# A change to a kernel

A Trainium2 kernel in Tile. Each change is traced through the code before it is run; then its result is given, and at the end why.

## The inputs

From the reference program:

~~~python
kernel_name = 'mk_gps_d4_gnn_r16_1f8160'
~~~

The reference program's inputs, by name, type and shape:

~~~text
x: float32 [3125, 256]
src: int32 [50000]
dst: int32 [50000]
edge_weight: float32 [50000]
L0_gnn_W: float32 [256, 256]
L0_gnn_att_src: float32 [4, 64]
L0_gnn_att_dst: float32 [4, 64]
L0_gnn_bias: float32 [256]
L0_gnn_gamma: float32 [256]
L0_gnn_beta: float32 [256]
L0_mix_w_qkv: float32 [256, 768]
L0_mix_b_qkv: float32 [768]
L0_mix_kln_g: float32 [32]
L0_mix_kln_b: float32 [32]
L0_mix_vln_g: float32 [32]
L0_mix_vln_b: float32 [32]
L0_mix_w1: float32 [256, 256]
L0_mix_b1: float32 [256]
L0_mix_w2: float32 [256, 256]
L0_mix_b2: float32 [256]
L0_ffn_gate_w: float32 [256, 8]
L0_ffn_gate_b: float32 [8]
L0_ffn_W1: float32 [8, 256, 512]
L0_ffn_b1: float32 [8, 512]
L0_ffn_W2: float32 [8, 512, 256]
L0_ffn_b2: float32 [8, 256]
L1_gnn_c1_w1: float32 [256, 256]
L1_gnn_c1_b1: float32 [256]
L1_gnn_c1_w2: float32 [256, 256]
L1_gnn_c1_b2: float32 [256]
L1_gnn_c1_g: float32 [256]
L1_gnn_c1_b: float32 [256]
L1_gnn_bn1_g: float32 [256]
L1_gnn_bn1_b: float32 [256]
L1_gnn_c2_w1: float32 [256, 256]
L1_gnn_c2_b1: float32 [256]
L1_gnn_c2_w2: float32 [256, 256]
L1_gnn_c2_b2: float32 [256]
L1_gnn_c2_g: float32 [256]
L1_gnn_c2_b: float32 [256]
L1_gnn_bn2_g: float32 [256]
L1_gnn_bn2_b: float32 [256]
L1_mix_W_qkv: float32 [256, 384]
L1_mix_W_out: float32 [128, 256]
L1_mix_b_out: float32 [256]
L1_ffn_Wg: float32 [256, 8]
L1_ffn_bg: float32 [8]
L1_ffn_bias: float32 [8]
L1_ffn_W1: float32 [8, 256, 512]
L1_ffn_b1: float32 [8, 512]
L1_ffn_W2: float32 [8, 512, 256]
L1_ffn_b2: float32 [8, 256]
L2_gnn_W: float32 [256, 256]
L2_gnn_att_src: float32 [8, 32]
L2_gnn_att_dst: float32 [8, 32]
L2_gnn_bias: float32 [256]
L2_gnn_gamma: float32 [256]
L2_gnn_beta: float32 [256]
L2_mix_W_qkv: float32 [256, 768]
L2_mix_b_qkv: float32 [768]
L2_mix_W_out: float32 [256, 256]
L2_mix_b_out: float32 [256]
L2_ffn_attention_mask: float32 [8, 1, 1, 256]
L2_ffn_wr: float32 [256, 1]
L2_ffn_br: float32 [1]
L2_ffn_w1: float32 [256, 1024]
L2_ffn_b1: float32 [1024]
L2_ffn_w2: float32 [1024, 256]
L2_ffn_b2: float32 [256]
L3_gnn_W1: float32 [256, 512]
L3_gnn_b1: float32 [512]
L3_gnn_W2: float32 [512, 512]
L3_gnn_b2: float32 [512]
L3_gnn_W3: float32 [512, 256]
L3_gnn_b3: float32 [256]
L3_mix_wq: float32 [256, 256]
L3_mix_wk: float32 [256, 256]
L3_mix_wv: float32 [256, 256]
L3_mix_wo: float32 [256, 256]
L3_mix_bo: float32 [256]
L3_mix_ln_k_g: float32 [64]
L3_mix_ln_k_b: float32 [64]
L3_mix_ln_v_g: float32 [64]
L3_mix_ln_v_b: float32 [64]
L3_ffn_Wr: float32 [256, 8]
L3_ffn_br: float32 [8]
L3_ffn_ln_g: float32 [8, 256]
L3_ffn_ln_b: float32 [8, 256]
L3_ffn_W1: float32 [8, 256, 1024]
L3_ffn_b1: float32 [8, 1024]
L3_ffn_W2: float32 [8, 1024, 256]
L3_ffn_b2: float32 [8, 256]
~~~

## The kernel

This version passes the check below. Parts that the changes do not touch are left out, as marked.

~~~python
import math
from contextlib import ExitStack
import concourse.bass as bass
import concourse.tile as tile
from concourse import bass_isa, mybir
from concourse._compat import with_exitstack
from concourse.masks import make_identity
F32 = mybir.dt.float32
BF16 = mybir.dt.bfloat16
I32 = mybir.dt.int32
F32R = mybir.dt.float32r
AF = mybir.ActivationFunctionType
ALU = mybir.AluOpType
AX = mybir.AxisListType
ET = mybir.EngineType
PSUM = bass.MemoryType.PSUM
DRAM = bass.MemoryType.DRAM
P = 128
N = 3125
D = 256
NB = 25
NP = NB * P
# ... lines 23 to 27 left out
NS = 416
G = 4
NE = 8
ES = 56
DX = D + 4
# ... lines 33 to 36 left out
QS = NS // 4
RS = 16
NR = 40
# ... lines 40 to 48 left out
def bc(ap, shape):
    idx, full = [], []
    own = list(ap.shape)
    for n in shape:
        if n is None:
            idx.append(slice(None))
            full.append(own.pop(0))
        else:
            idx.append(None)
            full.append(n)
    assert not own
    return ap[tuple(idx)].to_broadcast(full)
class Net:
    def __init__(self, ctx, tc, a, out):
# ... lines 63 to 65 left out
        self.dram = ctx.enter_context(tc.tile_pool(name="dram", bufs=1, space=DRAM))
# ... lines 67 to 71 left out
        self.row = c.tile([P, 1], F32, name="row")
        nc.gpsimd.iota(self.row, pattern=[[0, 1]], base=0, channel_multiplier=1,
                       allow_small_or_imprecise_dtypes=True)
        self.before = c.tile([P, P], F32, name="before")
        nc.vector.tensor_scalar(self.before, self.cols, self.row, None, op0=ALU.is_lt)
        self.earlier = c.tile([P, P], F32, name="earlier")
        nc.vector.tensor_scalar(self.earlier, self.cols, self.row, None, op0=ALU.is_gt)
        self.real = c.tile([P, 1], F32, name="real")
        nc.vector.tensor_scalar(self.real, self.row, float(LAST), None, op0=ALU.is_lt)
# ... lines 81 to 87 left out
        self.ones = c.tile([P, P], F32, name="ones")
# ... lines 89 to 93 left out
        self.sent = self.dram.tile([NE * NP, DX], F32, name="sent")
# ... lines 95 to 103 left out
    def pool(self, name, bufs, space=None, side=None):
        more = {} if space is None else dict(space=space)
        return self.tc.tile_pool(name=name, bufs=bufs, side=side, reuse_waits="tile", **more)
# ... lines 107 to 116 left out
    def rows(self, pool, name):
# ... lines 118 to 120 left out
        self.nc.sync.dma_start(t, bass.AP(tensor=w.tensor, offset=w.offset, ap=[[0, P], [1, n]]))
        return t
    def edges(self):
        nc, tc, c = self.nc, self.tc, self.ec
        self.src = c.tile([P, NS], I32, name="src")
        self.dl = c.tile([P, NS], F32, name="dl")
        self.ew = c.tile([P, NS], F32, name="ew")
        self.blk = c.tile([1, NS], I32, name="blk")
        self.gathers = c.tile([1, 1], I32, name="gathers")
        self.counted = self.dram.tile([NP, NB * P], BF16, name="counted")
# ... lines 131 to 135 left out
        self.links = self.rc.tile([NE, 2, NS], F32, name="links")
        self.islast = self.rc.tile([P, NS], BF16, name="islast")
        self.listed = listed = self.dram.tile([NC * P, 4], F32, name="listed")
        with self.pool("edge", 1, side="right") as p:
            dst = p.tile([EP, EC], I32, name="dst")
            nc.sync.dma_start(dst, self.a["dst"])
            nxt = p.tile([EP, EC], I32, name="nxt")
# ... lines 143 to 146 left out
            srcs = p.tile([EP, EC], I32, name="srcs")
# ... lines 148 to 165 left out
            nc.vector.tensor_tensor(nf, rec[:, :, 1], nf, ALU.is_gt)
            nc.vector.tensor_reduce(bad[:EP], nf, axis=AX.X, op=ALU.add)
            badi = p.tile([1, 1], I32, name="badi")
            with self.pool("bad_ps", 1, PSUM) as ps:
                q = ps.tile([P, 1], F32, name="q")
                nc.tensor.matmul(q[0:1], bad, self.ones[:, 0:1], start=True, stop=True)
# ... lines 172 to 174 left out
            with tc.If(unsorted > 0):
                half = self.dram.tile([E, 4], F32, name="half")
                self.sort_by(rec, P, "low", half)
                with self.pool("again", 1) as ap:
# ... lines 179 to 185 stand in the diff
            lv = listed.rearrange("(c e) f -> c (e f)", e=P)
            nc.sync.dma_start(fl[:, 0, :], lv[:, 1:2].rearrange("c o -> o c"))
# ... lines 188 to 193 stand in the diff
            sf = p.tile([1, 2, NC + 1], F32, name="sf")
            nc.vector.tensor_copy(sf[:, 1, :NC], fli[:, 0, :])
            nc.vector.memset(sf[:, 1, NC:], 0.0)
            nc.vector.memset(sf[:, 0, 0:1], 0.0)
            k = p.tile([1, NC], F32, name="k")
            nc.vector.tensor_tensor(k, fli[:, 1, :], fli[:, 0, :], ALU.subtract)
# ... lines 200 to 204 left out
            for i in range(2):
                nc.tensor.matmul(sb[:, i, :NC + 1], self.ones[0:1, :n], sf[:, i, :], start=True, stop=True)
# ... lines 207 to 220 left out
            chunk = p.tile([n, 4], I32, name="chunk")
# ... lines 222 to 225 left out
            nc.vector.tensor_tensor(b, t, sfb[:, 0, :], ALU.subtract)
            nc.vector.tensor_tensor(b, b, sfb[:, 1, :], ALU.add)
            nc.vector.tensor_scalar(b, b, float(NB - 1), None, op0=ALU.min)
            low = p.tile([n, 4], F32, name="low")
            nc.vector.tensor_scalar(low, t, sb[:, 0, NC:NC + 1], FAR, op0=ALU.is_ge, op1=ALU.mult)
            nc.vector.scalar_tensor_tensor(low, b, float(P), low, op0=ALU.mult, op1=ALU.add)
            got = p.tile([n, 4, 4 * P], F32, name="got")
            for i in range(4):
                nc.gpsimd.indirect_dma_start(out=got[:, i, :], out_offset=None, in_=lv,
                                             in_offset=bass.IndirectOffsetOnAxis(ap=chunk[:, i:i + 1], axis=0))
            rows = p.tile([n, 3, 4, P], F32, name="rows")
            gv = got.rearrange("n i (e f) -> n i e f", f=4)
            for i in range(4):
                nc.vector.tensor_scalar(rows[:, 1, i, :], gv[:, i, :, 1], low[:, i:i + 1], float(P),
                                        op0=ALU.subtract, op1=ALU.min)
            nc.vector.tensor_scalar(rows[:, 1], rows[:, 1], -1.0, None, op0=ALU.max)
            nc.scalar.copy(rows[:, 0], gv[:, :, :, 0])
            nc.scalar.copy(rows[:, 2], gv[:, :, :, 2])
            trb = p.tile([n, 4, P], BF16, name="trb")
            nc.vector.tensor_copy(trb, rows[:, 1])
            nc.sync.dma_start(self.dl_rows.rearrange("(k t) e -> t k e", k=4), trb)
            si = p.tile([n, 4, P], I32, name="si")
            nc.vector.tensor_copy(si, rows[:, 0])
            for to, op, by in ((self.lo_rows, ALU.bitwise_and, 127), (self.hi_rows, ALU.logical_shift_right, 7),
                               (self.lo2_rows, ALU.bitwise_and, 255), (self.hi2_rows, ALU.logical_shift_right, 8)):
                ti = p.tile([n, 4, P], I32, name="ti", bufs=2)
# ... lines 252 to 255 left out
            for j, out in enumerate((self.src, self.dl, self.ew)):
                q = ps.tile([P, NS], F32, name="tr", bufs=2)
                for i in range(4):
                    nc.tensor.transpose(q[:, i * n:(i + 1) * n], rows[:, j, i, :], self.ident[:n, :n])
# ... lines 260 to 264 left out
            self.runs(ps, rows[:, 1], b)
    def runs(self, ps, dl, b):
        nc, tc, n = self.nc, self.tc, QS
        with self.pool("run", 1, side="right") as p:
            reset, pen = (self.marks[:, i] for i in range(2))
            later, earlier = (self.sides[:, i] for i in range(2))
            before = p.tile([n, 4, P], F32, name="before")
            nc.vector.tensor_scalar(before, dl, 0.0, None, op0=ALU.is_lt)
            after = p.tile([n, 4, P], F32, name="after")
# ... lines 274 to 324 left out
    def sort_by(self, rec, nk, what, to):
        nc, tc = self.nc, self.tc
        with self.pool("so", 1) as p, self.pool("so2", 2) as p2, \
# ... lines 328 to 341 left out
            after = p.tile([P, P], F32, name="after")
# ... lines 343 to 428 left out
    def feat(self, q, xT, s, n, w, f0, more=()):
# ... lines 430 to 433 left out
    def norm_group(self, p, ps, b, keep_xn=False, each=None, turn=True):
# ... lines 435 to 447 left out
        if each is not None:
            each(p, ps, b, xn)
    def norm_x(self, ps=None, **how):
        with self.pool("ln", 2) as p, ExitStack() as own:
            if ps is None:
# ... lines 453 to 458 left out
    def gather(self, out, table, t):
        self.nc.gpsimd.indirect_dma_start(
            out=out, out_offset=None, in_=table,
            in_offset=bass.IndirectOffsetOnAxis(ap=self.src[:, t:t + 1], axis=0))
    def one_hot(self, pool, g, cols=None, **more):
        oh = pool.tile([P, G, P], F32, name="oh", **more)
        self.nc.vector.tensor_tensor(oh, bc(self.dl[:, g * G:(g + 1) * G], [None, None, P]),
                                     bc(self.cols if cols is None else cols, [None, G, None]), ALU.is_equal)
# ... lines 467 to 469 left out
    def kept(self, pool, kept, g, n, dtype, name, **more):
        oh = pool.tile([P, n, P], dtype, name=name, **more)
        self.nc.sync.dma_start(oh.rearrange("p j d -> p (j d)"), kept[g * P:(g + 1) * P])
        return oh
    def add_to(self, agg, t, q, w):
        at = agg.rearrange("p t w -> p (t w)")[:, bass.ds(self.block_of(t, ET.DVE) * w, w)]
# ... lines 476 to 479 left out
    def gather_sum(self, pool, ps, table, w, agg, weighted=False, ahead=7, steps=None, again=False):
# ... lines 481 to 483 left out
        for g in range(NS // G):
# ... lines 485 to 492 left out
            elif weighted:
# ... lines 494 to 504 left out
            if steps is not None:
                with self.tc.issue_after(self.summed.ins):
                    next(steps, None)
        self.add_group(agg, g, sums.pop(g))
    def sum_group(self, ps, oh, msg, w):
        n = 512 // w or 1
        out = []
        for j in range(G):
            if j % n == 0:
                q = ps.tile([P, 512], F32, name="g", bufs=4)
            r = q[:, (j % n) * w:(j % n + 1) * w]
# ... lines 516 to 522 stand in the diff
        M = nh * H
        lo, hi = ((self.lo_rows, self.hi_rows), (self.lo2_rows, self.hi2_rows))[kk - 1]
        rows = self.dram.tile([H, NS, P], F32, name=f"terms{H}")
        BG, LG = 1, 2
        tab = self.dram.tile([NP, H], F32, name=f"tab{H}")
        nc.sync.dma_start(tab.rearrange("(t p) h -> p t h", p=P), al)
        with self.pool("st", 1) as p, self.pool("st2", 2) as p2, \
# ... lines 530 to 534 left out
            for k in range(kk):
                n = (NB - k + kk - 1) // kk
                nc.vector.tensor_copy(rest[:, k, :n, :], al[:, k::kk, :])
            rf = rest.rearrange("p k n h -> p k (n h)")
            for i in range(3):
                nc.vector.tensor_copy(t3[:, :, i, :], rf)
                if i < 2:
                    nc.vector.tensor_tensor(rf, rf, t3[:, :, i, :], ALU.subtract)
# ... lines 543 to 545 left out
            nc.vector.tensor_scalar(far[:, 1], dl, float(P), LOW, op0=ALU.is_ge, op1=ALU.mult)
            nc.vector.tensor_tensor(far[:, 0], far[:, 0], far[:, 1], ALU.add)
            own = p.tile([P, 1], I32, name="own")
            nc.gpsimd.iota(own, pattern=[[0, 1]], base=0, channel_multiplier=1)
            for t in range(3 * QS, NS):
                self.gather(ase[:, t, :], tab, t)
# ... lines 552 to 554 left out
            head = p.tile([P, 1], F32, name="head")
            nc.vector.scalar_tensor_tensor(head, mine, -float(H), self.row, op0=ALU.mult, op1=ALU.add)
            pick = p.tile([P, H], F32, name="pick")
            nc.vector.tensor_scalar(pick, self.cols[:, :H], head, None, op0=ALU.is_equal)
            which = p.tile([P, 2], F32, name="which")
            for k in range(kk):
                nc.vector.tensor_scalar(which[:, k:k + 1], self.row, float(k * P), None, op0=ALU.add)
            wides = {}
            def wide(rows, g, n, name):
# ... lines 564 to 570 stand in the diff
                lw, hw = wide(lo, g, P, "lw"), wide(hi, g, M, "hw")
                oh = p2.tile([P, kk, G * P], BF16, name="ohl")
                for k in range(kk):
                    nc.vector.tensor_scalar(oh[:, k, :], lw, which[:, k:k + 1], None, op0=ALU.is_equal)
                q = ps.tile([P, G * P], F32, name="q1")
# ... lines 576 to 580 left out
            def select(g, hw, q):
# ... lines 582 to 589 left out
                if g % BG == BG - 1:
                    s, n = g // BG * BG * G, (g % BG + 1) * G
                    nc.scalar.dma_start(rows[:, s:s + n].rearrange("h t e -> h (t e)"), self._out[:, :n * P])
# ... lines 593 to 601 left out
            def scan(i):
                v = p.tile([QS, H, P], F32, name=f"v{i}")
                part = ase[:, i * QS:(i + 1) * QS, :]
                if i < 3:
                    nc.sync.dma_start(v, rows[:, i * QS:(i + 1) * QS].rearrange("h t e -> t h e"))
# ... lines 607 to 632 left out
            held = {}
            ng = 3 * QS // G
            for g in range(ng + 1):
                if g < ng:
# ... lines 637 to 642 stand in the diff
                        scan(i)
                if g == (ng - 12 if H > 4 else ng):
                    with tc.issue_after(picked.ins):
                        scan(3)
# ... lines 647 to 660 left out
            for i in range(4):
                v = vals[i]
                for h0 in range(0, H, 4):
# ... lines 664 to 669 left out
                    nc.scalar.copy(mxe[:, i * QS:(i + 1) * QS, h0:h0 + 4],
                                   q[:, :4 * QS].rearrange("p (h t) -> p t h", h=4))
    def gat_weights(self, pool, pre, H):
        nc = self.nc
        w = pool.tile([P, 2, D + 2 * H], F32, name=pre + "W")
        nc.sync.dma_start(w[:, :, :D], self.a[pre + "W"].rearrange("(k p) f -> p k f", p=P))
        att = [self.rows(pool, pre + "att_src"), self.rows(pool, pre + "att_dst")]
        bias = pool.tile([3, D + 2 * H], BF16, name="bias")
        nc.vector.memset(bias[:, D:], 0.0)
        nc.sync.dma_start(bias[:, :D], self.split3(pool, self.a[pre + "bias"], D, pre + "bias_3d"))
        for s in range(2):
            pr = pool.tile([P, 2, D], F32, name="pr", bufs=1)
            nc.vector.tensor_tensor(pr, w[:, :, :D], bc(att[s], [None, 2, None]), ALU.mult)
            nc.vector.tensor_reduce(w[:, :, D + s * H:D + (s + 1) * H], pr.rearrange("p t (h c) -> p t h c", h=H),
                                    axis=AX.X, op=ALU.add)
        return w, bias
    def gat_head(self, pool, ps, pre, H, weights, al, room=None):
        nc = self.nc
        w, bias = weights
        htab = self.dram.tile([NP, D], F32, name=pre + "htab")
        for b in range(0, NB, BB):
            to = pool.tile([P, BB, D], F32, name="xl", bufs=2) if room is None else room[:, b:b + BB, :D]
            for t in range(b, b + BB):
# ... lines 693 to 695 left out
                    nc.tensor.matmul(q, self.xT[:, k, t * P:(t + 1) * P], w[:, k, :], start=False, stop=(k == 1))
                nc.scalar.copy(to[:, t - b, :], q[:, :D])
                nc.vector.tensor_copy(al[:, :, t, :], q[:, D:].rearrange("p (s h) -> p s h", s=2))
            nc.sync.dma_start(htab[b * P:(b + BB) * P].rearrange("(t p) f -> p t f", p=P), to)
            if room is not None:
                nc.gpsimd.memset(room[:, b:b + BB, :], 0.0)
        return htab
    def gat(self, pool, pre, H, tiny, side, deg=None, after=None, during=None, head=None):
        nc, tc = self.nc, self.tc
        C = D // H
        W = D + 2 * H + 1
        agg = pool.tile([P, NB, W], F32, name="agg")
        al, htab = head or (pool.tile([P, 2, NB, H], F32, name="al"), None)
        both = pool.tile([P, NS, 2, H], F32, name="ase")
        if head is None:
            with self.pool("head", 1) as hp, self.pool("gat_ps", 3, PSUM) as ps:
                htab = self.gat_head(hp, ps, pre, H, self.gat_weights(hp, pre, H), al, agg)
        dm3 = pool.tile([P, NB, 2, H, 3], BF16, name="dm3")
        with self.pool("once", 1) as op:
            left = op.tile([P, NB, 2, H], F32, name="left")
            nc.vector.tensor_copy(left, al.rearrange("p s t h -> p t s h"))
            for i in range(3):
# ... lines 718 to 724 stand in the diff
        dmf = dm3.rearrange("p t s h k -> p (t s h k)")
        Z = 2
        ng = NS // G
        state = {}
        heads = agg[:, :, :D].rearrange("p t (h c) -> p t h c", h=H)
        with ExitStack() as own:
            steps = side(own)
# ... lines 732 to 734 left out
            pdt = [ps.tile([P, per, Z * G, 2, H, 3], F32, name=f"pd{i}") for i in range(2 // per)]
            pds = [t[:, i] for t in pdt for i in range(per)]
            room = 5 - len(pdt)
            def terms(k):
                t0, n = k * Z * G, Z * G
                dr = pool.tile([P, n, P], BF16, name="dr", bufs=1)
                rows = self.dl_rows[t0:t0 + n]
                self.paced = nc.sync.dma_start(dr, bass.AP(tensor=rows.tensor, offset=rows.offset,
                                                           ap=[[0, P], [P, n], [1, P]]))
                ohT = pool.tile([P, n, P], BF16, name="ohT", bufs=1)
                nc.vector.tensor_scalar(ohT, dr, self.row, None, op0=ALU.is_equal)
                pd = pds[k % 2]
                rows = pool.tile([P, n, 6 * H], BF16, name="stage")
                for j in range(n):
                    at = self.block_of(t0 + j, ET.Activation) * (6 * H)
                    nc.scalar.copy(rows[:, j, :], dmf[:, bass.ds(at, 6 * H)])
                state["pd", k] = pd, ohT, rows
            def look(k, i):
                pd, ohT, rows = state["pd", k]
                for j in range(i * G, (i + 1) * G):
                    nc.tensor.matmul(pd[:, j].rearrange("p s h k -> p (s h k)"), ohT[:, j, :], rows[:, j, :],
                                     start=True, stop=True)
            def weights(k):
# ... lines 758 to 761 left out
                mine = both[:, t0:t0 + n]
# ... lines 763 to 767 left out
                nc.vector.tensor_tensor(z, zs[:, :, 0, :], zs[:, :, 1, :], ALU.subtract)
# ... lines 769 to 776 left out
            def scale(g):
# ... lines 778 to 782 left out
                nc.vector.tensor_tensor(msg[:, :, D + H:D + 2 * H], both[:, g * G:(g + 1) * G, 1, :],
# ... lines 784 to 797 left out
            weights(0)
# ... lines 799 to 801 left out
            for g in range(ng + 1):
                if g < ng:
                    fetch(g)
                    k = g // Z
                    if g % Z == 0:
                        if k + 1 < ng // Z:
                            weights(k + 1)
                        if k + 2 < ng // Z:
                            terms(k + 2)
                    if k + 2 < ng // Z:
                        look(k + 2, g % Z)
                    scale(g)
                    sums(g)
                if g:
# ... lines 816 to 823 stand in the diff
        slots = 4 if H > 4 else 2
        own = room[:, :slots * BB * D].rearrange("p (k t f) -> p k t f", k=slots, f=D)
        at = slots * BB * D
        m, part, ws = (room[:, at + i * NB * H:at + (i + 1) * NB * H].rearrange("p (t h) -> p t h", h=H)
                       for i in range(3))
# ... lines 829 to 831 left out
        nc.sync.dma_start(gamma, bass.AP(tensor=g.tensor, offset=g.offset, ap=[[0, P], [1, D]]))
        if deg is not None:
            nc.vector.tensor_copy(deg, agg[:, :, D + 2 * H])
        nc.vector.tensor_scalar(none, agg[:, :, D + 2 * H], 1.0, -1.0, op0=ALU.min, op1=ALU.add)
        nc.vector.tensor_tensor(m, al[:, 0], bc(none, [None, None, H]), ALU.mult)
        nc.vector.tensor_tensor(m, agg[:, :, D + H:D + 2 * H], m, ALU.subtract)
        nc.vector.tensor_tensor(m, m, al[:, 1], ALU.add)
        nc.vector.scalar_tensor_tensor(m, m, 0.2, m, op0=ALU.mult, op1=ALU.max)
        nc.vector.tensor_tensor(ws, al[:, 0], al[:, 1], ALU.add)
        nc.vector.scalar_tensor_tensor(ws, ws, 0.2, ws, op0=ALU.mult, op1=ALU.max)
        nc.vector.tensor_tensor(ws, ws, m, ALU.subtract)
        nc.scalar.activation(ws, ws, AF.Exp)
        if tiny:
            nc.vector.scalar_tensor_tensor(part, agg[:, :, D:D + H], tiny, ws, op0=ALU.add, op1=ALU.add)
# ... lines 846 to 849 left out
        self.gat_end(pool, agg, heads, htab, H, own, part, ws, gamma, after)
    def gat_end(self, pool, agg, heads, htab, H, rooms, part, ws, gamma, after):
        nc = self.nc
        C = D // H
        then, between = after() if after is not None else (None, None)
        between = between or (lambda: None)
        for b in range(0, NB, BB):
            s = slice(b, b + BB)
            own = rooms[:, b // BB % rooms.shape[1]]
            nc.sync.dma_start(own, htab[b * P:(b + BB) * P].rearrange("(t p) f -> p t f", p=P))
            oh = own.rearrange("p t (h c) -> p t h c", h=H)
            few = BB if H == 4 else 2
            for t in range(few):
                for h in range(H):
                    nc.scalar.mul(oh[:, t, h, :], oh[:, t, h, :], ws[:, b + t, h:h + 1])
            if few < BB:
                nc.vector.tensor_tensor(oh[:, few:], oh[:, few:], bc(ws[:, b + few:b + BB], [None, None, None, C]),
# ... lines 867 to 871 left out
            mv, rs = self.stats(pool, lambda i: agg[:, b + i, :D], BB, "gat")
# ... lines 873 to 881 left out
            if then is not None:
                then(b)
    def add_rows(self, pool, *names):
        nc = self.nc
        s = self.rows(pool, names[0])
        for n in names[1:]:
            nc.vector.tensor_add(s, s, self.rows(pool, n))
# ... lines 889 to 924 left out
    def key_values(self, mw, mp, ps, w, bias, gb, hc, bd, nb=BB, apart=False):
        nc = self.nc
        ng = 512 // hc
# ... lines 928 to 932 left out
        if bias is not None:
            kv = mp.tile([P, nb, 512], F32, name="kv")
            left = kv[0:1, 0, :]
# ... lines 936 to 996 left out
        nc.vector.tensor_scalar(nbv, bv, float(N), None, op0=ALU.mult)
# ... lines 998 to 1015 left out
        pre = "L0_mix_"
# ... lines 1017 to 1055 left out
        pre = "L1_mix_"
# ... lines 1057 to 1102 left out
        pre = "L2_mix_"
# ... lines 1104 to 1215 left out
        pre = "L3_mix_"
# ... lines 1217 to 1244 left out
    def mixture(self, whole, mark, pre, names, kind, gate, gate_b, H, act, twice=False, affine=None):
# ... lines 1246 to 1252 left out
        run = p.tile([P, NE], F32, name="run")
# ... lines 1254 to 1257 left out
        has = {}
        def begin(own, ps=None):
            r1 = own.enter_context(self.pool("ro", 1, side="right"))
            r = own.enter_context(self.pool("ro2", 2, side="right"))
            few = ps
            if ps is None:
                few = own.enter_context(self.pool("ro_ps", 1, PSUM))
# ... lines 1265 to 1273 left out
        def route(b):
            r1, r, few, ps, xs, wg, bg, group = has["now"]
            mv, rs = self.stats(r, lambda i: self.x[:, b + i, :], BB, "ln")
            q = few.tile([P, 512], F32, name="mm")[:, :BB * NE].rearrange("p (i e) -> p i e", e=NE)
            rows = xs[:, b:b + BB, :D]
# ... lines 1279 to 1290 left out
            if twice:
                mv, rs = self.stats(r, lambda i: xn[:, i, :], BB, "l2")
                for i in range(BB):
                    self.normed(rows[:, i, :], xn[:, i, :], mv, rs, i)
            lg = r.tile([P, BB, NE], F32, name="lg")
# ... lines 1296 to 1308 left out
            q = few.tile([P, 512], F32, name="mm" if few is ps else "rk")[:, :2 * BB * NE].rearrange(
                "p (k i e) -> p k i e", k=2, e=NE)
            selr = sel.rearrange("p i e -> p (i e)")
            nc.tensor.matmul(q[:, 0].rearrange("p i e -> p (i e)"), self.earlier, selr, start=True, stop=True)
            nc.tensor.matmul(q[:, 1].rearrange("p i e -> p (i e)"), self.ones, selr, start=True, stop=True)
            pos = r.tile([P, BB, NE], F32, name="pos")
            for i in range(BB):
                nc.vector.tensor_tensor(pos[:, i, :], q[:, 0, i, :], run, ALU.add)
                nc.vector.tensor_tensor(run, run, q[:, 1, i, :], ALU.add)
# ... lines 1318 to 1322 left out
            both = r.tile([P, BB], F32, name="both")
            nc.vector.tensor_reduce(both, pos, axis=AX.X, op=ALU.add)
            nc.vector.tensor_tensor(at[:, :, 0], both, last, ALU.subtract)
            nc.vector.tensor_copy(at[:, :, 1], last)
            nc.vector.tensor_scalar(ids[:, b:b + BB, :], at, -1.0, None, op0=ALU.add)
            nc.vector.tensor_scalar(xs[:, b:b + BB, D + 2:], at, float(mark), None, op0=ALU.add)
            nc.vector.tensor_tensor(pos, pos, bc(last, [None, None, NE]), ALU.is_equal)
            nc.vector.tensor_tensor(pos, pos, c, ALU.mult)
            nc.vector.tensor_reduce(cw[:, b:b + BB, 1], pos, axis=AX.X, op=ALU.add)
            nc.vector.tensor_tensor(c, c, pos, ALU.subtract)
            nc.vector.tensor_reduce(cw[:, b:b + BB, 0], c, axis=AX.X, op=ALU.add)
            for i in range(BB):
                n = LAST if b + i == NB - 1 else P
                for k in range(2):
                    s = nc.gpsimd.indirect_dma_start(
                        out=self.sent,
                        out_offset=bass.IndirectOffsetOnAxis(ap=ids[:n, b + i, k:k + 1], axis=0),
                        in_=xs[:n, b + i, :], in_offset=None)
                    if b + i + k:
                        tc.declare_no_dep(s.ins, group=group, reason="every row has a place of its own")
                    tc.add_to_no_dep_group(group, s.ins)
        def rest():
            wp = whole.enter_context(self.pool("ew", 1))
            w2 = wp.tile([P, NE, nh * D], F32, name="w2")
            for e in range(NE):
# ... lines 1348 to 1351 left out
            with self.pool("own_ps", 1, PSUM) as few:
                ni = p.tile([P, NE], I32, name="ni")
                nc.vector.tensor_scalar(ni, run, 127.0, None, op0=ALU.add)
                nc.vector.tensor_scalar(ni, ni, 7, None, op0=ALU.logical_shift_right)
                nf = p.tile([P, NE], F32, name="nf")
                nc.vector.tensor_copy(nf, ni)
                zero = p.tile([P, NE], F32, name="zero")
                nc.vector.memset(zero, 0.0)
                st = p.tile([P, NE], F32, name="st")
                nc.vector.tensor_tensor_scan(st, nf, zero, 0.0, ALU.add, ALU.add)
                nc.vector.tensor_sub(st, st, nf)
                sl = p.tile([1, ES], F32, name="sl")
                nc.gpsimd.iota(sl, pattern=[[1, ES]], base=0, channel_multiplier=0,
                               allow_small_or_imprecise_dtypes=True)
                ex = p.tile([1, ES], F32, name="exf")
                nc.vector.memset(ex, 0.0)
                st0 = p.tile([1, ES], F32, name="st0")
                nc.vector.memset(st0, 0.0)
                for e in range(1, NE):
                    s = st[0:1, e:e + 1]
                    nc.vector.scalar_tensor_tensor(ex, sl, s, ex, op0=ALU.is_ge, op1=ALU.add)
                    t = p.tile([1, ES], F32, name="stt")
                    nc.vector.tensor_scalar(t, sl, s, s, op0=ALU.is_ge, op1=ALU.mult)
                    nc.vector.tensor_tensor(st0, st0, t, ALU.max)
                nc.vector.tensor_sub(sl, sl, st0)
                place = st0
                nc.vector.tensor_scalar(place, sl, float(P), None, op0=ALU.mult)
                nc.vector.scalar_tensor_tensor(place, ex, float(NP), place, op0=ALU.mult, op1=ALU.add)
                q = few.tile([P, ES], F32, name="own")
                nc.tensor.matmul(q, self.ones[0:1, :], place, start=True, stop=True)
                own, void = (p.tile([P, ES], F32, name=n) for n in ("own", "void"))
                nc.vector.tensor_scalar(own, q, self.row, float(1 + mark), op0=ALU.add, op1=ALU.add)
                nc.vector.tensor_scalar(void, q, self.row, float(2 * NP), op0=ALU.add, op1=ALU.add)
                nc.vector.tensor_scalar(sl, sl, float(NB - 1), float(P), op0=ALU.min, op1=ALU.mult)
                exi = p.tile([1, ES], I32, name="exi")
                nc.vector.tensor_copy(exi, ex)
                rows_at = p.tile([1, ES], I32, name="rows_at")
                nc.vector.scalar_tensor_tensor(rows_at, ex, float(NP), sl, op0=ALU.mult, op1=ALU.add)
            lp = whole.enter_context(self.pool("mo2", 1, side="right"))
            b2 = lp.tile([3, NE * D], BF16, name="b2")
            nc.sync.dma_start(b2, b2d)
            with self.pool("sl3", 3) as s3, self.pool("sl2", 2) as s2, \
# ... lines 1394 to 1396 left out
                def load(t):
                    at = nc.values_load(rows_at[0:1, t:t + 1], engines=(ET.SP,), min_val=0,
                                        max_val=NE * NP - P, skip_runtime_bounds_check_because=PLACE_RANGE)
                    more = (ET.DVE,) if affine is not None else ()
                    e = nc.values_load(exi[0:1, t:t + 1], engines=(ET.PE, ET.SP) + more, min_val=0,
                                       max_val=NE - 1, skip_runtime_bounds_check_because=EXPERT_RANGE)
                    xr = s3.tile([P, DX], F32, name="xr", bufs=5)
                    nc.sync.dma_start(xr, self.sent[bass.ds(at, P), :])
                    w1 = s3.tile([P, 2, H], F32, name="w1", bufs=4)
                    nc.sync.dma_start(w1, w1d[bass.ds(e * D, D), :].rearrange("(k p) f -> p k f", p=P))
                    br = s3.tile([P, nh], F32, name="br", bufs=4)
                    nc.sync.dma_start(br, a[b1n][bass.ds(e * P, P), :])
                    q = pt.tile([P, 2, P], F32, name="tx")
                    for k in range(2):
                        nc.tensor.transpose(q[:, k, :], xr[:, k * P:(k + 1) * P], self.ident)
                    xe = s2.tile([P, 2, P], F32, name="xe")
                    if affine is None:
                        nc.vector.tensor_copy(xe, q)
                    else:
                        for k in range(2):
                            nc.vector.tensor_scalar(xe[:, k, :], q[:, k, :], lg[:, bass.ds(e * 2 + k, 1)],
                                                    lb[:, bass.ds(e * 2 + k, 1)], op0=ALU.mult, op1=ALU.add)
                    o, v = own[:, t:t + 1], void[:, t:t + 1]
                    to = s3.tile([P, 2], F32, name="to")
                    nc.vector.tensor_scalar(to, xr[:, D:D + 2], v, None, op0=ALU.subtract)
                    nc.vector.scalar_tensor_tensor(to, xr[:, D + 2:], o, to, op0=ALU.is_equal, op1=ALU.mult)
                    toi = s3.tile([P, 1], I32, name="toi", bufs=5)
# ... lines 1424 to 1439 left out
                def second(t):
# ... lines 1441 to 1443 left out
                    nc.tensor.matmul(q, self.ones3, b2[:, bass.ds(e * D, D)], start=True, stop=False)
                    for c in range(nh):
                        nc.tensor.matmul(q, d["hT"][:, c, :], w2f[:, bass.ds(e * (nh * D) + c * D, D)],
# ... lines 1447 to 1449 left out
                    s = nc.gpsimd.indirect_dma_start(
                        out=self.back, out_offset=bass.IndirectOffsetOnAxis(ap=d["to"][:, 0:1], axis=0),
                        in_=y, in_offset=None)
                    if t:
                        tc.declare_no_dep(s.ins, group=pre + "y", reason="every place has a row of its own")
                    tc.add_to_no_dep_group(pre + "y", s.ins)
                for t in range(ES + 2):
                    if t < ES:
                        load(t)
                    if 0 <= t - 1 < ES:
                        first(t - 1)
                    if 0 <= t - 2 < ES:
                        second(t - 2)
            back = self.back[:2 * NP].rearrange("(k t p) f -> p t k f", k=2, p=P)
# ... lines 1464 to 1478 left out
    def exps(self, pool, lg):
# ... lines 1480 to 1483 left out
        nc.vector.tensor_tensor(e, lg, bc(m, [None, None, n]), ALU.subtract)
# ... lines 1485 to 1496 left out
    def top2(self, pool, once, v):
# ... lines 1498 to 1500 left out
        nc.vector.tensor_tensor(gt, other, own, ALU.is_gt)
# ... lines 1502 to 1509 left out
    def layer0(self):
        with ExitStack() as whole:
            rest = []
            def after():
                begin, route, r = self.mixture(whole, 0, "L0_ffn_", ("W1", "b1", "W2", "b2"), "plain", "L0_ffn_gate_w",
                                        ["L0_ffn_gate_b"], 512, AF.Gelu)
                head = whole.enter_context(ExitStack())
                begin(head)
                rest.extend((head.close, r))
                return lambda b: all(True for _ in route(b)), None
            with self.pool("mix", 1) as mw, self.pool("gnn", 1) as gw, self.pool("gnn2", 2) as gp:
# ... lines 1521 to 1529 stand in the diff
                self.gat(pool, "L0_gnn_", 4, 1e-16, lambda own: self.mix0(mw, own), deg=self.deg, after=after,
                         during=empty, head=self.head0)
            for f in rest:
                f()
    def batch_norm(self, pool, h, g, b, name):
        nc = self.nc
        mv = pool.tile([P, 2, 2], F32, name=name + "mv")
        for k in range(2):
            st = pool.tile([P, 7, 6], F32, name=name + "st")
# ... lines 1539 to 1549 left out
    def conv_head(self, pool, ps, i, src):
        nc = self.nc
        pre = f"L1_gnn_c{i}_"
# ... lines 1553 to 1555 left out
        tab = self.dram.tile([NP, D], F32, name=pre + "tab")
        agg = pool.tile([P, NB, D], F32, name="agg")
# ... lines 1558 to 1583 left out
    def layer1(self):
        nc, tc = self.nc, self.tc
        self.norm_x()
        with self.pool("rooms", 1) as c, self.pool("gnn", 1) as gw, self.pool("gnn2", 2) as gp, \
# ... lines 1588 to 1594 left out
            def loop(tab, agg, more, over=80, **how):
                def both():
                    for g in range(NS // G):
                        next(steps, None)
                        for _ in range((g + 1) * 80 // over - g * 80 // over):
                            next(more, None)
                        yield
                self.gather_sum(pool, ps, tab, D, agg, weighted=True, steps=both(), **how)
                for _ in more:
                    pass
            self.rooms = c.tile([P, NR, 2 * NB], BF16, name="rooms")
            self.run_blk = c.tile([1, NR], I32, name="run_blk")
# ... lines 1607 to 1609 left out
            with self.pool("sort", 1, side="right") as bp:
# ... lines 1611 to 1620 left out
            hp = own.enter_context(self.pool("res", 1, side="right"))
# ... lines 1622 to 1649 left out
    def layer2(self):
        self.norm_x()
        with ExitStack() as whole:
            then = []
            def after():
# ... lines 1655 to 1689 left out
    def ffn2(self, whole):
        nc, tc = self.nc, self.tc
        keep = N // 2 - 1
        pre = "L2_ffn_"
# ... lines 1694 to 1733 left out
        def rest():
# ... lines 1735 to 1739 left out
            with self.pool("rk", 1, side="right") as r, self.pool("rk2", 2, side="right") as r2, \
# ... lines 1741 to 1754 left out
                    b = r2.tile([P, nd], I32, name="bits")[:, :n]
# ... lines 1756 to 1783 left out
                both = r.tile([P, 2, NB], F32, name="both")
# ... lines 1785 to 1796 left out
                run = r.tile([P, 2, NB], F32, name="run")
# ... lines 1798 to 1854 left out
        nc.vector.scalar_tensor_tensor(s, s, float(RS), f, op0=ALU.mult, op1=ALU.add)
        nc.vector.tensor_tensor(slots, e, s, ALU.subtract)
        nc.vector.tensor_scalar(s, s, float(NS), None, op0=ALU.min)
# ... lines 1858 to 1863 left out
    def sorted_edges(self, p, ps, own, cols):
# ... lines 1865 to 1867 left out
        M = NB * n
        at, slots = (p.tile(s, t, name=x) for s, t, x in (([1, NR], I32, "at"), ([P, NR], F32, "slots")))
        ident, ones, less = (p.tile([P, P], BF16, name=x) for x in ("identb", "onesb", "lessb"))
# ... lines 1871 to 1909 left out
        for i in range(NR // RB):
# ... lines 1911 to 1914 left out
            run = p.tile([P, M], BF16, name="run")
# ... lines 1916 to 1952 left out
        H = 12
# ... lines 1954 to 1997 left out
        pre = "L3_gnn_"
# ... lines 1999 to 2141 left out
    def gcn3(self):
        nc, tc = self.nc, self.tc
        with self.pool("gnn", 1) as gw, self.pool("gnn2", 2) as gp:
# ... lines 2145 to 2148 left out
            tabs = [self.dram.tile([NP, n], F32, name=f"L3_tab{i}") for i, n in enumerate((256, 512, 256))]
            def store(i, b, n, rows):
                nc.sync.dma_start(tabs[i][b * P:(b + n) * P].rearrange("(t p) f -> p t f", p=P), rows)
            agg = gw.tile([P, NB, 512], F32, name="agg")
# ... lines 2153 to 2203 left out
    def layer3(self):
        nc, tc = self.nc, self.tc
        with ExitStack() as whole:
# ... lines 2207 to 2209 left out
            unfit = nc.values_load(self.gathers[0:1, 0:1], min_val=0, max_val=3 * P,
                                   skip_runtime_bounds_check_because="a count of rows, in three ways")
# ... lines 2212 to 2220 left out
            rest()
    def store(self):
        nc = self.nc
        o = self.out
        for b in range(0, NB - 1, 6):
            nc.sync.dma_start(o[b * P:(b + 6) * P].rearrange("(t p) f -> p t f", p=P), self.x[:, b:b + 6, :])
        nc.sync.dma_start(o[(NB - 1) * P:N], self.x[:LAST, NB - 1, :])
GAT_ONE = ("agg", "al", "ase", "dm3", "zeros")
CONV_ONE = ("agg",)
class Pools:
    def __init__(self, long, short, names):
        self.long, self.short, self.names = long, short, names
    def tile(self, shape, dtype, name, **more):
        long = name in self.names or name.startswith("L")
        return (self.long if long else self.short).tile(shape, dtype, name=name, **more)
@with_exitstack
def tile_gps(ctx: ExitStack, tc: tile.TileContext, a: dict, out: bass.AP):
    net = Net(ctx, tc, a, out)
    net.deg = net.c.tile([P, NB], F32, name="deg")
    with net.pool("edges", 1) as net.ec:
        with net.pool("xT", 1) as net.xp:
            net.xT = net.xp.tile([P, 2, NP], F32, name="xT")
            last = net.layer3()
            with net.pool("runs", 1) as net.rc:
                net.edges()
# ... lines 2246 to 2253 stand in the diff
                for f in (net.layer1, net.ffn1):
                    f()
                next(last)
                net.layer2()
            next(last)
    for _ in last:
        pass
    net.store()
def laid_out(inputs):
# ... lines 2263 to 2265 left out
    a["x"] = np.concatenate([a["x"], np.zeros((NP - N, D), a["x"].dtype)])
# ... lines 2267 to 2294 left out
    for l in (0, 1, 3):
        b = a[f"L{l}_ffn_b1"]
        a[f"L{l}_ffn_b1"] = b.reshape(NE, -1, P).transpose(0, 2, 1).reshape(NE * P, -1)
# ... lines 2298 to 2315 left out
~~~

## The check

Each version is built for the chip and then run in the instruction-level simulator with its race detector on. The run must end, and the outputs must be finite and agree with the reference within bounds. A version can fail by a data race, a semaphore race, a deadlock, NaN or inf, wrong values, a read of memory that it has not written, or a refusal by the build. The simulator fills memory that was never written with NaN and refuses most reads of bytes that still belong to an earlier tile. Tile gives a tile its slot at its first write; tiles of one tag take their slots in the order in which the code first writes them, while other ready work may be reordered; a deadlock over slots is found when the kernel is built.

## Change 1, to the kernel above

~~~diff
--- before.py
+++ after.py
@@ -179,7 +179,7 @@
                     rec2 = ap.tile([EP, EC, 4], F32, name="rec2")
                     nc.sync.dma_start(rec2, half.rearrange("(p c) f -> p c f", c=EC))
                     self.sort_by(rec2, NB, "high", listed)
-    def slots(self):
+    def slots(self, then):
         nc, tc, listed = self.nc, self.tc, self.listed
         with self.pool("slot", 1, side="right") as p, self.pool("slot_ps", 1, PSUM) as ps:
             fl = p.tile([1, 2, NC], F32, name="fl")
@@ -188,6 +188,7 @@
             at = 4 * (P - 1) + 1
             nc.scalar.dma_start(fl[:, 1, :NC - 1], lv[:NC - 1, at:at + 1].rearrange("c o -> o c"))
             nc.scalar.dma_start(fl[:, 1, NC - 1:], listed[E - 1:E, 1:2])
+            then()
             fli = p.tile([1, 2, NC], I32, name="fli")
             nc.vector.tensor_copy(fli, fl)
             nc.vector.tensor_scalar(fli, fli, 7, None, op0=ALU.logical_shift_right)
@@ -516,7 +517,7 @@
             self.summed = self.nc.tensor.matmul(r, oh[:, j, :], msg[j], start=True, stop=True)
             out.append(r)
         return out
-    def source_terms(self, pool, al, H, ase, mxe):
+    def source_terms(self, pool, al, H, ase, mxe, during=None):
         nc, tc = self.nc, self.tc
         kk = 2 if H > 4 else 1
         nh = (NB + kk - 1) // kk
@@ -564,7 +565,8 @@
                 if g % LG == 0:
                     t = p2.tile([P, LG * G * P], BF16, name=name, bufs=3)
                     r = rows[g * G:(g + LG) * G]
-                    nc.sync.dma_start(t[:n], bass.AP(tensor=r.tensor, offset=r.offset, ap=[[0, n], [1, LG * G * P]]))
+                    self.paced = nc.sync.dma_start(t[:n], bass.AP(tensor=r.tensor, offset=r.offset,
+                                                                  ap=[[0, n], [1, LG * G * P]]))
                     wides[name] = t
                 return wides[name][:, (g % LG) * G * P:(g % LG + 1) * G * P]
             def look_up(g):
@@ -637,6 +639,8 @@
                     held[g] = look_up(g)
                 if g:
                     picked = select(g - 1, *held.pop(g - 1))
+                if during is not None and g % 10 == 9:
+                    during()
                 done = g * G
                 for i in range(2):
                     if (i + 1) * QS <= done - 3 * G < (i + 1) * QS + G:
@@ -718,7 +722,7 @@
                 nc.vector.tensor_copy(dm3[..., i], left)
                 if i < 2:
                     nc.vector.tensor_tensor(left, left, dm3[..., i], ALU.subtract)
-        self.source_terms(pool, al[:, 0], H, both[:, :, 0, :], both[:, :, 1, :])
+        self.source_terms(pool, al[:, 0], H, both[:, :, 0, :], both[:, :, 1, :], during)
         if head is not None:
             for b in range(0, NB, BB):
                 nc.gpsimd.memset(agg[:, b:b + BB, :], 0.0)
@@ -816,8 +820,8 @@
                     self.add_group(agg, g - 1, state.pop(("q", g - 1)))
                 if g % 6:
                     next(steps, None)
-                if g < ng and during is not None:
-                    during(g)
+                elif during is not None:
+                    during()
             for _ in steps:
                 pass
         room = both.rearrange("p t s h -> p (t s h)")
@@ -1521,9 +1525,10 @@
                 pool = Pools(gw, gp, GAT_ONE)
                 zeros = pool.tile([P, DX], F32, name="zeros")
                 self.nc.vector.memset(zeros, 0.0)
-                def empty(g):
-                    if g % 4 == 0 and g // 4 < NB:
-                        r = g // 4 * 8 * P
+                rooms = iter(range(0, NE * NP, 8 * P))
+                def empty():
+                    r = next(rooms, None)
+                    if r is not None:
                         with self.tc.issue_after(self.paced.ins):
                             self.nc.sync.dma_start(self.sent[r:r + 8 * P].rearrange("(p k) f -> p k f", p=P),
                                                    bc(zeros, [None, 8, None]))
@@ -2246,8 +2251,8 @@
                 with net.pool("terms0", 1) as tp:
                     al = tp.tile([P, 2, NB, 4], F32, name="al0")
                     with net.pool("head", 1) as hp, net.pool("head_ps", 3, PSUM) as ps:
-                        weights = net.gat_weights(hp, "L0_gnn_", 4)
-                        net.slots()
+                        weights = []
+                        net.slots(lambda: weights.extend(net.gat_weights(hp, "L0_gnn_", 4)))
                         net.norm_x(ps, keep_xn=True)
                         net.head0 = al, net.gat_head(hp, ps, "L0_gnn_", 4, weights, al)
                     net.layer0()
~~~

### Trace

1. The diff, hunk by hunk.
 - `slots` takes a callable `then`; no buffer is altered.
 - `then()` runs after the three DMAs into `fl` and before `fli` is made.
 - `source_terms` takes `during=None`.
 - In `wide`, the load on the sync queue is now remembered as `self.paced`; its operands keep their values.
 - In the lookup loop, `during()` runs when `g % 10 == 9`.
 - `gat` hands `during` on to `source_terms`.
 - In the main loop of `gat`, `during(g)` at every g becomes `during()` where `g % 6` is 0.
 - `empty` takes its start row from an iterator `rooms`, and still writes 1024 rows of `self.sent` from `zeros`.
 - At the top, `gat_weights` moves from before `slots` into its callable, and `weights` becomes a list.

2. Hunks 1, 2 and 9: the type of `weights`. `gat_weights` ends with `return w, bias`, a pair. `weights.extend(pair)` makes `[w, bias]`. `gat_head` opens with `w, bias = weights`, which unpacks a two-element list as well as a tuple. The lambda is called once, inside `slots`, before `net.gat_head(hp, ps, "L0_gnn_", 4, weights, al)` runs. So the list is full at that read.

3. Does the moved block meet a pool that is not open, or a new peak of space? `hp` is opened by the `with` around both calls, and `slots` opens "slot" with `side="right"` inside it. Previously the weight tiles were made in `hp` before "slot" opened and lived through it; now they are made while it is open. The same tiles are alive beside the slot tiles either way, so the peak gains no tile. `hp` already grows after a later pool has come and gone, since `gat_head` makes `xl` in it after `norm_x`. The printed lines of `gat_weights` use no PSUM tile, so "slot_ps" is not crowded by them. `split3` and `rows` are partly left out; both are handed the pool, and their operands are unchanged.

4. Can the moved block hold up `slots` in a cycle? The block's printed DMAs read inputs (`self.a[...]`) or, for `bias`, what `split3` returns, and its printed vector work reads `w`, `pr` and the `att` rows. Nothing in its printed lines reads `fl`, `fli` or another tile of `slots`, and nothing in `slots` reads `w` or `bias`. `pr` has `bufs=1` and is made twice (s = 0, 1): the second multiplication waits for the first `tensor_reduce`, which precedes it on VectorE. `fli` then reads `fl` after its three DMAs, an ordinary tracked dependency. The block's VectorE work merely fills that wait. No cycle.

5. Hunk 3 to 5: is `self.paced` set before the first `during()`? In the loop, g = 0 calls `look_up(0)`, which calls `wide(lo, 0, P, "lw")` and `wide(hi, 0, M, "hw")`; 0 % 2 is 0, so both loads are issued and `self.paced` is the `hw` one. The first call of `during` is at g = 9. At g = 8 both loads were issued again, so the edge goes to the `hw` load of g = 8. `LG * G * P` is 1024 elements and `t[:n]` is as before. The attribute is thus bound earlier than in the main loop, where `terms` used to bind it first.

6. Does the ordering edge bite its own tail? `tc.issue_after` adds an edge to instructions on the same engine; the load and the zero fill are both `nc.sync.dma_start`. The fill waits for the memset of `zeros` and for the issue of the remembered load. That load waits for one of three `lw`/`hw` slots, freed by the comparison or selection of an earlier group. Those readers need earlier loads and PSUM results, never a fill. Could a fill queued on sync block later loads? A fill's data dependency is the VectorE memset of `zeros`, traced in `layer0` before `gat`; that memset does not wait on any lookup result. So later loads can proceed.

7. How many fills now? `NE * NP` is 8 × 25 × 128 = 25,600 and the step is 1024, so `rooms` yields 25 starts, 0 to 24,576. In `source_terms`, `ng = 3 * QS // G` with `QS` = 416 // 4 = 104, so `ng` = 78 and g runs 0 to 78. Calls fall at 9, 19, 29, 39, 49, 59, 69: seven. 79 is not reached.

8. In `gat`, `ng = NS // G` = 104 and g runs 0 to 104. `g % 6` is zero at 0, 6, ..., 102: eighteen calls. 7 + 18 = 25, exactly the number of starts. The suspicion that the tail of `sent` stays unwritten closes here. The last fill is `sent[24576:25600]`, in bounds, made at g = 102. The old condition `g % 4 == 0 and g // 4 < NB` also made 25 (g = 0 to 96).

9. Does `elif` change when `steps` advances? `next(steps, None)` still runs for exactly the g with `g % 6` nonzero, and `for _ in steps` drains the rest. The old guard `g < ng` dropped only g = 104; 104 % 6 is 2, so the new branch does not run there either. For `during` None the `elif` is false and nothing happens.

10. Operands of a fill: destination `(p k) f -> p k f` with p = 128 gives [128, 8, 260]; `bc(zeros, [None, 8, None])` gives [128, 8, 260], source step 0. The Trainium skill's DMA page allows a source to repeat; every destination element is named once. Both sides lead with 128. `zeros` is [P, DX], in `GAT_ONE`, so it comes from the single-buffer pool `gw`, and its memset is traced before `gat`. No other tile takes its tag in the printed lines.

11. Who else touches `self.sent`? The scatters in `route` and the loads in `rest`. In layer 0, `route` comes from `after()`, called in `gat_end`, after the loop of `gat` has traced all 25 fills. The scatters' `declare_no_dep` names a group that scatters alone join; the fills are not put in it. The first scatter has no `declare_no_dep` (`if b + i + k` is 0 there), so it has its dependency on the fills. The skill's DMA page says that two DMAs on one engine are not ordered in completion, so this rests on semaphores that Tile makes from the tracked accesses to `sent`. The fills are the same kind of instruction as before, only earlier. No earlier writer or reader of `sent` within layer 0 appears in the printed lines.

12. Does a fill meet another access during `source_terms`? That code writes the DRAM tiles `terms{H}` and `tab{H}`, and gathers from `tab`. `sent` is a DRAM tile of its own. No overlap.

13. Other callers of `gat`: layer 2's call is left out. With `during` left at None nothing changes. A callback that took g would fail, but no printed line shows one.

14. Weighing. The riskiest new access is the early fill of `sent` in the lookup loop, paced by a load that had to be bound first; `self.paced = nc.sync.dma_start(t[:n], ...)` at g = 0 closes that, and the 7 + 18 = 25 count closes coverage. The moved weights are bound before `gat_head` and add no peak. What is left uncertain is in `split3`, the left-out layer 2 call and scheduling with "slot" open. The forecast is a pass.

Verdict before the run: it passes the check (chance of passing: 91 in 100).

### Result

The version passed the check. It also gave the right result on a Trainium2 chip.

## Why change 1 passed

A near version produced NaN or inf:

~~~text
NonfiniteError: sent_86 has 26260 nan elements, 78.90625%
~~~

From that version to this one (the hunks that bear on the fault; 7 others are left out):

~~~diff
--- before.py
+++ after.py
@@ -639,4 +640,6 @@
                 if g:
                     picked = select(g - 1, *held.pop(g - 1))
+                if during is not None and g % 10 == 9:
+                    during()
                 done = g * G
                 for i in range(2):
@@ -817,4 +821,6 @@
                 if g % 6:
                     next(steps, None)
+                elif during is not None:
+                    during()
             for _ in steps:
                 pass
@@ -1376,16 +1378,8 @@
                     nc.vector.tensor_scalar(t, sl, s, s, op0=ALU.is_ge, op1=ALU.mult)
                     nc.vector.tensor_tensor(st0, st0, t, ALU.max)
-                    t = p.tile([1, ES], F32, name="stt")
-                    nc.vector.tensor_scalar(t, sl, s, more[:, e:e + 1], op0=ALU.is_ge, op1=ALU.mult)
-                    nc.vector.tensor_tensor(left, left, t, ALU.add)
                 nc.vector.tensor_sub(sl, sl, st0)
-                nc.vector.scalar_tensor_tensor(left, sl, -float(P), left, op0=ALU.mult, op1=ALU.add)
                 place = st0
                 nc.vector.tensor_scalar(place, sl, float(P), None, op0=ALU.mult)
                 nc.vector.scalar_tensor_tensor(place, ex, float(NP), place, op0=ALU.mult, op1=ALU.add)
-                q = few.tile([P, ES], F32, name="left")
-                nc.tensor.matmul(q, self.ones[0:1, :], left, start=True, stop=True)
-                filled = wp.tile([P, ES], I32, name="filled")
-                nc.vector.tensor_scalar(filled, q, self.row, -1.0, op0=ALU.is_gt, op1=ALU.mult)
                 q = few.tile([P, ES], F32, name="own")
                 nc.tensor.matmul(q, self.ones[0:1, :], place, start=True, stop=True)
@@ -1413,6 +1407,4 @@
                     xr = s3.tile([P, DX], F32, name="xr", bufs=5)
                     nc.sync.dma_start(xr, self.sent[bass.ds(at, P), :])
-                    bits = xr.bitcast(I32)
-                    nc.vector.tensor_tensor(bits, bits, filled[:, t:t + 1].to_broadcast([P, DX]), ALU.bitwise_and)
                     w1 = s3.tile([P, 2, H], F32, name="w1", bufs=4)
                     nc.sync.dma_start(w1, w1d[bass.ds(e * D, D), :].rearrange("(k p) f -> p k f", p=P))
@@ -1532,6 +1524,15 @@
             with self.pool("mix", 1) as mw, self.pool("gnn", 1) as gw, self.pool("gnn2", 2) as gp:
                 pool = Pools(gw, gp, GAT_ONE)
+                zeros = pool.tile([P, DX], F32, name="zeros")
+                self.nc.vector.memset(zeros, 0.0)
+                rooms = iter(range(0, NE * NP, 8 * P))
+                def empty():
+                    r = next(rooms, None)
+                    if r is not None:
+                        with self.tc.issue_after(self.paced.ins):
+                            self.nc.sync.dma_start(self.sent[r:r + 8 * P].rearrange("(p k) f -> p k f", p=P),
+                                                   bc(zeros, [None, 8, None]))
                 self.gat(pool, "L0_gnn_", 4, 1e-16, lambda own: self.mix0(mw, own), deg=self.deg, after=after,
-                         head=self.head0)
+                         during=empty, head=self.head0)
             for f in rest:
                 f()
~~~

The place most easily broken is coverage: the loads `nc.sync.dma_start(xr, self.sent[bass.ds(at, P), :])` take 128 whole rows, while `route` scatters only the chosen ones. The fills must therefore reach every row of `sent` before any such load.

`rooms = iter(range(0, NE * NP, 8 * P))` gives 25,600 / 1,024 = 25 starts. `if during is not None and g % 10 == 9` fires seven times (9 to 69 of 0 to 78), and the `elif` under `if g % 6` fires eighteen times (0 to 102 of 0 to 104). 7 + 18 = 25. The scatters are traced later, in `gat_end`, and the fills stay out of their group.

The near version has no fills. Its message counts 26,260 NaN elements at 78.90625%, so 33,280 elements = 128 x 260 were examined. 26,260 / 260 = 101 whole rows, so 27 rows had been written. That is likely an `xr` load of a partly filled slot. It masked afterwards with `filled` and `ALU.bitwise_and`, but the check objected to the NaN in `sent`, before the mask could count.

The deciding rule, that memory never written holds NaN and may not be used, comes from the stated check and the message.

The trace in hindsight. The forecast was right. Steps 7 and 8 decided it: 25 starts and 7 + 18 calls, recounted and correct, and step 11 for the order before the scatters.

Step 1's "at every g" is false: the old guard `if g < ng` gave g = 0 to 103 of 0 to 104; step 9 already has it. Step 11's "only earlier" is false for the last four fills: the first of them was made at g = 84 of the main loop and still is; the other three were made at g = 88, 92 and 96 and are now made at 90, 96 and 102, which is still before the scatters of `gat_end`.

The pass settles the doubts in steps 3 and 13, `split3` and the layer 2 call, as far as build and simulator go. Those two steps, and the group name in step 11, rested on left-out lines.

To carry over. When the clearing of a scatter buffer is split over callbacks in two loops, count the calls of both loops against the blocks to be cleared, and check that all are traced before the first scatter; a mask applied after the load does not satisfy a check on unwritten memory.
